# A change to a kernel

A Trainium2 kernel in raw Bass. Each change is traced through the code before it is run; then its result is given, and at the end why.

## The inputs

The reference program's inputs, by name, type and shape:

~~~text
x: float32 [32, 64, 1024]
itok_B_0_15: int32 [32]
itok_B_3_7: int32 [32]
L0_cond_weights: float32 [16, 64, 64]
L0_ffn_weight: float32 [1024, 1024]
L0_ffn_lora_A: float32 [8, 1024, 16]
L0_ffn_lora_B: float32 [8, 16, 1024]
L0_ffn_gw1: float32 [32, 1024]
L0_ffn_gb1: float32 [32]
L0_ffn_ln_gamma: float32 [32]
L0_ffn_ln_beta: float32 [32]
L0_ffn_gw2: float32 [8, 32]
L0_ffn_gb2: float32 [8]
L1_cond_weight: float32 [8, 1024, 1024]
L1_ffn_w_gate: float32 [2752, 1024]
L1_ffn_w_up: float32 [2752, 1024]
L1_ffn_w_down: float32 [1024, 2752]
~~~

## The kernel

This version passes the check below. Parts that the changes do not touch are left out, as marked.

~~~python
from contextlib import ExitStack
import concourse.bass as bass
from concourse import mybir
F32 = mybir.dt.float32
F16 = mybir.dt.float16
I8 = mybir.dt.int8
I32 = mybir.dt.int32
U8 = mybir.dt.uint8
I16 = mybir.dt.int16
ALU = mybir.AluOpType
ACT = mybir.ActivationFunctionType
X = mybir.AxisListType.X
ds = bass.ds
P = 128
NB, SEQ, D = 32, 64, 1024
NTOK = NB * SEQ
NT = NTOK // P
# ... lines 18 to 24 left out
INNER = 2752
# ... lines 26 to 42 left out
NPIECE_G = 16
PIECE_G = INNER * D // P // NPIECE_G
NPIECE = 24
PIECE = -(-2 * INNER * D // P // NPIECE)
F_PERM, F_COND, F_READ, F_WRITE, F_SECOND, F_RANK, F_ADP, F_CUM, F_USED = 0, 32, 64, 84, 104, 124, 144, 152, 160
NFIELD = 161
NXR = 6
NX1 = 3
NSG = 3
NSD = 6
QT = NT // 4
MIXES = {0: (0, 1), 1: (2,), 2: (3,), 3: (4,), 4: (5,), 5: (6, 7), 6: (8,), 7: (9,), 8: (10,), 9: (11, 12), 10: (13,),
         11: (14,), 12: (15,)}
# ... lines 56 to 65 stand in the diff
         10: (14,), 11: (15,), 12: ()}
GATE_STEPS = ((1, 0, 0, True), (3, 3, 2, True), (4, 4, 1, True), (5, 5, 3, True),
              (2, 1, 0, False), (6, 2, 2, False), (0, 6, 3, False))
STEPS = ((1, 0, 0, True), (3, 3, 2, True), (4, 4, 1, True), (5, 5, 3, True),
         (0, 1, 0, False), (6, 2, 2, False), (2, 6, 3, False))
def build_program(nc, x, adapter_id, cond_id, cond_w, w0, lora_a, lora_b, gw1, gb1, ln_g, ln_b, gw2, gb2,
                  w1, w_gate, w_up, w_down, out):
    ctx = ExitStack()
    with ctx:
        def sb(name, shape, dt):
            return ctx.enter_context(nc.sbuf_tensor(name, shape, dt))
        def sem(name):
            return ctx.enter_context(nc.semaphore(name))
# ... lines 79 to 106 left out
        cond_bd = view(region_w, 32, [NT, P], F32)
# ... lines 108 to 110 left out
        stat_gate = [view(region_w, 40 + 5.5 * i, [PIECE_G], F32) for i in range(NSG)]
        gate_prod = [view(region_w, 57, [QT, E, GH], F32)] * 3 + [view(region_q, 48, [QT, E, GH], F32)]
        tmp = view(region_w, 64, [NT, ER + GH], F32)
# ... lines 114 to 120 left out
        stat_in = [view(region_q, 7.25 * i, [PIECE], F32) for i in range(4)] + \
# ... lines 122 to 148 left out
        stat_g = sb("stat_g", [P, NPIECE_G], F32)
        stat_u = sb("stat_u", [P, NPIECE // 2], F32)
        stat_d = sb("stat_d", [P, NPIECE // 2], F32)
# ... lines 152 to 164 left out
        ix_adp_r, ix_key_r, ix_tmp, ix_onehot, ix_adp_b, ix_lt, ix_le, ix_shift, ix_pair, ix_run, ix_upto = \
            [ix_rows[:, i, :] for i in range(11)]
        ix_pair, ix_run, ix_upto = ix_pair[:, 0:NSLOT], ix_run[:, 0:NADP], ix_upto[:, 0:NADP]
        ix_part, ix_adp, ix_cnd, ix_key, ix_rank, ix_adps, ix_adps1, ix_first, ix_since, ix_start, ix_new, \
            ix_before, ix_gm, ix_nxt, ix_used, ix_last = [ix_cols[:, i:i + 1] for i in range(16)]
        ix_v = [ix_cols[:, 16 + i:17 + i] for i in range(4)]
        hid = view(region_w, 74.0, [QT, GH], F32)
        hid2 = view(region_w, 74.5, [QT, GH], F32)
        row = view(region_w, 75.0, [8, NT], F32)
        gts = view(region_w, 76.0, [6, NT, E], F32)
# ... lines 175 to 177 left out
        def q_bank(ic, kind):
            return bank16((6, 7, 6 if isinstance(ic, int) and ic < 3 else 4)[kind])
        def gate_bank(n, s):
            return pair[1][:, H:D] if isinstance(n, int) and n == 0 else pair[0][:, s * H:(s + 1) * H]
        ix_ps = pair[0]
        def bank16(i):
            return pair[i // 2][:, (i % 2) * H:(i % 2 + 1) * H].bitcast(F16)
        ids_loaded = sem("ids_loaded")
        small_loaded = sem("small_loaded")
        gw1_loaded = sem("gw1_loaded")
        lora_loaded = sem("lora_loaded")
        w0_loaded = [sem(f"w0_loaded{i}") for i in range(KC)]
        w_loaded = [sem(f"w_loaded{i}") for i in range(4)]
        x_loaded = [sem(f"x_loaded{i}") for i in range(NXR)]
        cond_loaded = [sem(f"cond_loaded{i}") for i in range(4)]
        consts_ready = sem("consts_ready")
        index_step = sem("index_step")
        index_sorted = sem("index_sorted")
        index_sum = sem("index_sum")
        index_ready = sem("index_ready")
        gw1_transposed = sem("gw1_transposed")
        ag_high = sem("ag_high")
        ag_low = sem("ag_low")
        w0_transposed = sem("w0_transposed")
        w0_high = sem("w0_high")
        w0_low = sem("w0_low")
        w_high = sem("w_high")
        w_low = sem("w_low")
        w_stored = [sem(f"w_stored{i}") for i in range(4)]
        y_done = sem("y_done")
        y_high = sem("y_high")
        y_low = sem("y_low")
        tmp_done = sem("tmp_done")
        tmp_copied = sem("tmp_copied")
        gate_step = sem("gate_step")
        quarter_step = sem("quarter_step")
        var_ready = sem("var_ready")
        gap_ready = sem("gap_ready")
        count_ready = sem("count_ready")
        tmpw_ready = sem("tmpw_ready")
        gate_std = sem("gate_std")
        gate_exp = sem("gate_exp")
        counted = sem("counted")
        tmpw_transposed = sem("tmpw_transposed")
        tmpw_high = sem("tmpw_high")
        tmpw_low = sem("tmpw_low")
        acc_released = sem("acc_released")
        main_done = sem("main_done")
        lora_done = sem("lora_done")
        x1_ready = sem("x1_ready")
        x1_transposed = sem("x1_transposed")
        x1_high = sem("x1_high")
        x1_low = sem("x1_low")
        x1_stored = [sem(f"x1_stored{i}") for i in range(NX1)]
        w1_loaded = sem("w1_loaded")
        piece_loaded = [sem(f"piece_loaded{i}") for i in range(NSD)]
        up_summed = sem("up_summed")
        down_summed = sem("down_summed")
        gate_summed = sem("gate_summed")
        stat_summed = sem("stat_summed")
        stat_step = sem("stat_step")
        mean_done = sem("mean_done")
        scales_ready = sem("scales_ready")
        z_done = sem("z_done")
        z_copied_a = sem("z_copied_a")
        z_copied_v = sem("z_copied_v")
        z_transposed = sem("z_transposed")
        z_high = sem("z_high")
        z_low = sem("z_low")
        slots_done = sem("slots_done")
        wq_loaded = [sem(f"wq_loaded{i}") for i in range(6)]
# ... lines 249 to 295 left out
        def loop(eng, start, end):
            return nc.Fori(start, end, engines=bass.OrderedEngineSet([eng.engine]), hint_back_edge=True)
        def wait_if(eng, sem, n):
            if not isinstance(n, int) or n > 0:
                eng.wait_ge(sem, n)
# ... lines 301 to 307 left out
        def field(eng, at, i, hi, least=0):
            return eng.value_load(ixi[0:1, ds(at + i, 1)], min_val=least, max_val=hi)
        wd_view = w_down.rearrange("(t p) i -> p t i", p=P)
        def load_q(eng, p, h, n, last=False, kinds=range(3)):
            rows, cols = ((IC - 1) * P, LAST) if last else ((p + h * NP) * P, P)
            for kind in kinds:
                if not isinstance(p, int) or n >= 2:
                    eng.wait_ge(q_turned[kind], n - 1)
                if kind < 2:
                    eng.dma_start((wq_gate, wq_up)[kind][h][0:cols, :], (w_gate, w_up)[kind][ds(rows, cols), :])\
                       .then_inc(wq_loaded[2 * kind + h], 16)
                else:
                    eng.dma_start(wq_down[h].rearrange("p (t i) -> p t i", t=KC)[:, :, 0:cols],
                                  wd_view[:, :, ds((p + h * NP - 1) * P + P, cols)]).then_inc(wq_loaded[4 + h], 16)
        gate_flat, up_flat, down_flat = [w.rearrange("a b -> (a b)").rearrange("(p n) -> p n", p=P)
# ... lines 323 to 336 stand in the diff
                          wa[h][:, 1:8, :].rearrange("p a b -> p (a b)")).then_inc(wa_stored[h], 16)
        def store_wb(eng, p):
            eng.wait_ge(wb_ready, p + 1)
            eng.dma_start(wb_dram[:, :, ds(p, 1), :].rearrange("o p a d -> p o (a d)"), wd[:, 0:7, :])\
               .then_inc(wb_stored, 16)
        def bank(s, i):
            return pair[2 * s + i // 2][:, (i % 2) * H:(i % 2 + 1) * H]
        W0_PAIR = (3, 1, 0, 2)
        INDEX_ALL = 7
        FIRST_OPTIONAL = NSLOT - 3
        def stores(r):
            return 32 * (r + 1)
        def gate_pieces(s):
            return len(range(s, NPIECE_G, NSG)) if s < NSG else 0
        def x1_stores(i):
            return 16 * len(range(i, NT, NX1))
        block = ctx.enter_context(nc.Block())
        @block.sync
        def _(sp):
            def load_x(t):
                slot = t % NXR
                wait_if(sp, acc_released, t - NXR + 1)
                b0 = field(sp, F_PERM, 2 * t, NB - 1)
                b1 = field(sp, F_PERM, 2 * t + 1, NB - 1)
                sp.dma_start(x_nat[slot][0:SEQ, :], x_rows[ds(b0 * SEQ, SEQ), :]).then_inc(x_loaded[slot], 16)
                sp.dma_start(x_nat[slot][SEQ:P, :], x_rows[ds(b1 * SEQ, SEQ), :]).then_inc(x_loaded[slot], 16)
            def load_w(row_i, j):
                for q in range(4):
                    if j == 0:
                        sp.wait_ge(w0_transposed, q + 1)
                    else:
                        sp.wait_ge(w_low, 4 * j + q - 3)
                    sp.dma_start(w_nat[q], w1_rows[ds(row_i + (4 * (j % 2) + q) * P, P), :]).then_inc(w_loaded[q], 16)
            def load_sum(p):
                s = p % NSG
                if p < NSG:
                    sp.wait_ge(ag_high, 3)
                    sp.wait_ge(ag_low, 3)
                wait_if(sp, gate_summed, p - NSG + 1)
                sp.dma_start(stat_gate[s], gate_flat[:, p * PIECE_G:(p + 1) * PIECE_G]).then_inc(piece_loaded[s], 16)
            sp.dma_start(ids_row_i, adapter_id.partition_broadcast(NB)).then_inc(ids_loaded, 16)
            sp.dma_start(ids_col_i[:, 0:1], adapter_id.unsqueeze(1)).then_inc(ids_loaded, 16)
            sp.dma_start(ids_col_i[:, 1:2], cond_id.unsqueeze(1)).then_inc(ids_loaded, 16)
            for r in range(0, KC, 2):
                sp.dma_start(w0_nat[r], w0[r * P:(r + 1) * P, :]).then_inc(w0_loaded[r], 16)
            sp.wait_ge(index_ready, 1)
            for t in range(3):
                load_x(t)
            for dst, src in ((g1b[:, :], gb1), (lng[:, :], ln_g), (lnb[:, :], ln_b),
                             (g2w, gw2.rearrange("e h -> (e h)")), (g2b[:, :], gb2)):
                sp.dma_start(dst, src.partition_broadcast(P)).then_inc(small_loaded, 16)
            sp.wait_ge(index_ready, INDEX_ALL)
            used = field(sp, F_USED, 0, NADP)
            for m in range(NT):
                if m == 0:
                    for t in range(3, NXR):
# ... lines 393 to 396 left out
                elif m + NXR - 1 < NT:
                    load_x(m + NXR - 1)
                row_i = field(sp, F_ADP, m // 2, NADP - 1) * D
                if m < 2:
                    load_w(row_i, m)
                else:
                    with sp.If(used > m // 2):
                        load_w(row_i, m)
                for p in SUMS_AT.get(m + 1, ()):
                    load_sum(p)
            def load_rank(r):
                for s in range(2):
# ... lines 409 to 428 stand in the diff
                before = field(sp, F_CUM, r - 2, NSLOT, least=1) if r >= 2 else None
                with sp.If(used > r):
                    sp.wait_ge(w1_loaded, 32 * r)
                    if r >= 2:
# ... lines 433 to 442 stand in the diff
                store_wa(sp, p - 1, 0, 2 * p - 2)
                load_q(sp, p, 1, 2 * p + 1)
                store_wb(sp, p - 1)
                store_wa(sp, p - 1, 1, 2 * p - 1)
            load_q(sp, NP - 1, 0, IC - 2)
            store_wa(sp, NP - 2, 0, IC - 4)
            load_q(sp, NP - 1, 1, IC - 1, last=True)
            store_wb(sp, NP - 2)
            store_wa(sp, NP - 2, 1, IC - 3)
            store_wb(sp, NP - 1)
            def load_products(q, o):
                wait_if(sp, step_done, q - 1)
# ... lines 455 to 509 left out
        def _(pool):
# ... lines 511 to 536 left out
            def low_inter(g, u, s):
                pool.wait_ge(inter_high, g * NP + u + 1)
                pool.tensor_tensor(at(iop[:, 1], u), st[s][:, 0:7], at(iop[:, 0], u), ALU.subtract)\
# ... lines 540 to 546 left out
        def _(pe):
# ... lines 548 to 563 left out
            ix_sum(ix_ps[0:1, 0:NB], ix_part, ix_onehot)
# ... lines 565 to 570 left out
            ix_sum(ix_ps[0:NB, 97:98], ix_lt, ix_start)
            ix_sum(ix_ps[0:NB, 98:99], ix_le, ix_new)
            ix_sum(ix_ps[0:NB, 99:100], ix_shift, ix_adps1)
# ... lines 574 to 587 left out
            def mix(t):
# ... lines 589 to 597 left out
                mm.then_inc(y_done, 1)
# ... lines 599 to 630 left out
            def lora(t):
                if t == 0:
                    pe.wait_ge(tmpw_low, 2)
                elif t == 2:
                    pe.wait_ge(acc_released, NT)
# ... lines 636 to 642 left out
            def turn_x1(t):
                pe.wait_ge(x1_ready, t + 1)
                if t == 0:
                    pe.wait_ge(acc_released, NT - 1)
# ... lines 647 to 649 left out
            for m in range(NT - 1):
# ... lines 651 to 660 left out
                if m == NT - 3:
                    pe.wait_ge(count_ready, 1)
                    pe.wait_ge(tmp_copied, NT)
# ... lines 664 to 666 left out
            pe.wait_ge(y_low, NT)
            for t in range(NT):
# ... lines 669 to 671 left out
            main(NT - 1, (0, 1, 2))
            lora(0)
            main(NT - 1, (3,))
            turn_x1(0)
            lora(1)
            def linear(k, s, turn_at={}, lora_at={}):
                rank = field(pe, F_RANK, k, NADP - 1)
                at = field(pe, F_READ, k, NB * SEQ)
                if k == 0:
                    pe.wait_ge(acc_released, NT)
                if k < 2:
                    pe.wait_ge(x1_ready, k + 1)
                pe.wait_ge(x1_low, min(k + 1, NT))
# ... lines 685 to 752 left out
            pe.wait_ge(x1_ready, NT)
# ... lines 754 to 868 left out
        def _(act):
# ... lines 870 to 875 left out
            def y_part(t):
                act.wait_ge(y_done, t + 1)
# ... lines 878 to 881 left out
                high(tmp[:, t, :], pair[1][:, s * H:s * H + ER + GH], 1.0 / PROD).then_inc(tmp_copied, 1)
            def w_part(j, q):
                act.wait_ge(w_loaded[q], 16 * j + 16)
                wait_if(act, w_stored[q], 16 * j)
                high(w_split[q][:, 0], w_nat[q], WGT_SCALE).then_inc(w_high, 1)
            def store_w(j, q):
                act.wait_ge(w_low, 4 * j + q + 1)
                act.dma_start(w1s_rows[4 * j + q], w_split[q].rearrange("p s i -> p (s i)")).then_inc(w_stored[q], 16)
            def w_step(j):
                for q in range(4):
                    w_part(j, q)
                    if q > 0:
                        store_w(j, q - 1)
                store_w(j, 3)
            def sum_gate(p):
                s = p % NSG
                act.wait_ge(piece_loaded[s], 16 * (p // NSG + 1))
                act.activation(stat_gate[s], stat_gate[s], ACT.Abs, accum_out=stat_g[:, p:p + 1]).then_inc(gate_summed, 1)
            def gate_root(j):
                own = slice(j * QT, (j + 1) * QT)
                act.wait_ge(var_ready, j + 1)
                act.activation(row[:, 2, own], row[:, 1, own], ACT.Sqrt).then_inc(gate_std, 1)
            act.wait_ge(ids_loaded, 48)
            for r in range(1, KC, 2):
                act.dma_start(w0_nat[r], w0[r * P:(r + 1) * P, :]).then_inc(w0_loaded[r], 16)
                if r == 1:
                    act.dma_start(gw1_nat[0:GH, :], gw1).then_inc(gw1_loaded, 16)
            act.dma_start(lora_b_nat, lora_b.rearrange("e r o -> (e r) o")).then_inc(lora_loaded, 16)
            high_w0(0)
            high_w0(1)
            act.wait_ge(gw1_transposed, 1)
            high(ag[:, 0, :, ER:ER + GH], pair[2][:, 0:KC * GH].rearrange("p (k c) -> p k c", k=KC),
# ... lines 914 to 919 left out
            high(ag[:, 0, :, 0:ER], lora_a_nat.rearrange("p k e r -> p k (e r)"), WGT_SCALE).then_inc(ag_high, 1)
            high(lb[:, 0, :], lora_b_nat, WGT_SCALE).then_inc(ag_high, 1)
            used = field(act, F_USED, 0, NADP)
            for m in range(1, NT + 1):
                mixes, gates = MIXES.get(m, ()), GATES.get(m, ())
                for t in mixes[:1]:
                    y_part(t)
                for t in gates[:1]:
                    tmp_part(t)
                for t in mixes[1:]:
                    y_part(t)
                for t in gates[1:]:
                    tmp_part(t)
                if m == NT - 3:
                    gate_root(3)
                    act.wait_ge(gap_ready, 1)
                    act.activation(row[:, 5, :], row[:, 4, :], ACT.Exp).then_inc(gate_exp, 1)
                j = m - 1
                if j < 2:
                    w_step(j)
                else:
                    with act.If(used > j // 2):
                        w_step(j)
                if m - 1 in QUARTER_AT and m - 1 != NT - 3:
# ... lines 944 to 949 stand in the diff
            def store_x1(t):
                act.wait_ge(x1_ready, t + 1)
                act.dma_start(x1_dram[t * P:(t + 1) * P, :], x1_nat[t % NX1]).then_inc(x1_stored[t % NX1], 16)
            def x1_part(t):
                act.wait_ge(x1_transposed, t + 1)
                high(act_t[:, 0, :, t * P:(t + 1) * P], ps8[2], ACT_SCALE).then_inc(x1_high, 1)
            store_x1(0)
            x1_part(0)
            store_x1(1)
            def copy_z(k, s):
                act.wait_ge(z_done, k + 1)
                high(z_nat[s][:, 0:H], pair[s][:, 0:H], 1.0 / PROD).then_inc(z_copied_a, 1)
            def high_z(k):
                d0 = field(act, F_WRITE, k, WRITE_DUMMY * SEQ)
                d1 = field(act, F_SECOND, k, SECOND_DUMMY * SEQ)
# ... lines 965 to 975 stand in the diff
                for t in TURNS[k]:
                    x1_part(t)
                for t in LORAS[k][:-1]:
                    store_x1(t)
                copy_z(k, k % 2)
                for t in LORAS[k][-1:]:
# ... lines 982 to 992 stand in the diff
                    act.wait_ge(down_summed, NPIECE // 2)
                    load_q(act, 0, 0, 0)
                    load_q(act, 0, 1, 1, kinds=(0, 1))
            act.wait_ge(x1_ready, NT)
            load_q(act, 0, 1, 1, kinds=(2,))
            def round_q(n, h, p):
                for kind in ((1, 2), (1, 2, 0))[h]:
                    act.wait_ge(clipped[kind], n + 1)
                    tile = (wq_gate[h], wq_up[h], wq_down[h])[kind]
                    act.activation(tile, tile, ACT.Copy, bias=ROUND, scale=inv[:, kind:kind + 1])\
                       .then_inc(rounded[kind] if kind else rounded_odd, 1)
            def store_q(n, h, p, kinds=(2, 0, 1)):
# ... lines 1005 to 1106 left out
                    high_inter(g, NP - 1, 0)
                if g < NG - 1:
                    high_t(g, 0)
                down(g)
                if g < NG - 1:
                    for k in range(1, KC // 2):
                        high_t(g, k)
        @block.vector
        def _(v):
            ps8 = [p[:, :].rearrange("p (k c) -> p k c", k=KC) for p in pair]
            def low(dst, src, scale, hi):
                return v.scalar_tensor_tensor(out=dst, in0=src, scalar=scale, in1=hi,
                                              op0=ALU.mult, op1=ALU.subtract)
            step = [0]
            def then(instruction):
                step[0] += 1
                instruction.then_inc(index_step, 1)
                v.wait_ge(index_step, step[0])
            def compare(dst, row, column, op, scale=None):
                if scale is None:
                    return v.tensor_scalar(dst, row, column, None, op)
                return v.tensor_scalar(dst, row, column, scale, op, ALU.mult)
            nums = iota[0:NB, :]
            v.wait_ge(consts_ready, 2)
            then(v.tensor_copy(iota[:, :], iota_i[:, :]))
            then(v.tensor_copy(ix_part, part_i[0:NB, :]))
            v.wait_ge(ids_loaded, 48)
            then(v.tensor_copy(ix_adp, ids_col_i[:, 0:1]))
            then(v.tensor_copy(ix_cnd, ids_col_i[:, 1:2]))
            then(v.tensor_copy(ix_adp_r, ids_row_i))
            then(v.scalar_tensor_tensor(out=ix_key_r, in0=ix_adp_r, scalar=float(NB), in1=nums,
                                        op0=ALU.mult, op1=ALU.add))
            then(v.scalar_tensor_tensor(out=ix_key, in0=ix_adp, scalar=float(NB), in1=ix_part,
                                        op0=ALU.mult, op1=ALU.add))
            then(v.tensor_copy(ix_adp_b, ix_adp.broadcast_to([NB, NB])))
            then(compare(ix_tmp, ix_key_r, ix_key, ALU.is_lt))
            then(v.tensor_reduce(ix_rank, ix_tmp, X, ALU.add))
            compare(ix_onehot, nums, ix_rank, ALU.is_equal).then_inc(index_sorted, 1)
            v.tensor_scalar(ix_lt, nums, ix_part, None, ALU.is_gt).then_inc(index_step, 1)
            v.tensor_scalar(ix_le, nums, ix_part, None, ALU.is_ge).then_inc(index_step, 1)
            v.tensor_scalar(ix_shift, nums, 1.0, ix_part, ALU.add, ALU.is_equal).then_inc(index_step, 1)
            step[0] += 3
            v.wait_ge(index_sum, 1)
            v.tensor_copy(ixi[:, 0:F_READ], ix_ps[0:1, 0:2 * NB]).then_inc(index_ready, 1)
            then(v.tensor_copy(ix_adps, ix_ps[0:NB, 96:97]))
            then(v.tensor_scalar(ix_adps1, ix_adps, 1.0, None, ALU.add))
            then(compare(ix_tmp, ix_ps[0:NB, 64:96], ix_adps, ALU.is_lt))
            then(v.tensor_reduce(ix_first, ix_tmp, X, ALU.add))
            then(v.tensor_tensor(ix_since, ix_part, ix_first, ALU.subtract))
            then(v.tensor_copy(odd_i, ix_since))
            then(v.tensor_scalar(odd_i, odd_i, 1, None, ALU.bitwise_and))
            then(v.tensor_copy(ix_start, odd_i))
            then(v.tensor_scalar(ix_start, ix_start, -1.0, 1.0, ALU.mult, ALU.add))
            v.tensor_scalar(ix_new, ix_since, 0.0, None, ALU.is_equal).then_inc(index_sorted, 1)
            v.wait_ge(index_sum, 2)
            then(v.tensor_copy(ix_before, ix_ps[0:NB, 97:98]))
            then(v.tensor_scalar(ix_gm, ix_ps[0:NB, 98:99], -1.0, None, ALU.add))
            then(v.tensor_tensor(ix_nxt, ix_ps[0:NB, 99:100], ix_adps1, ALU.is_equal))
            then(v.tensor_copy(ix_used, ix_ps[0:NB, 100:101]))
            then(v.tensor_scalar(ix_last, ix_used, -1.0, None, ALU.add))
            then(v.tensor_scalar(ix_v[0], ix_part, float(SEQ), float(-READ_DUMMY * SEQ), ALU.mult, ALU.add))
            then(v.tensor_scalar(ix_v[1], ix_part, float(SEQ), float(-WRITE_DUMMY * SEQ), ALU.mult, ALU.add))
            then(v.tensor_scalar(ix_v[2], ix_part, float(SEQ), float((1 - SECOND_DUMMY) * SEQ), ALU.mult, ALU.add))
            then(v.tensor_tensor(ix_v[2], ix_v[2], ix_nxt, ALU.mult))
            then(v.tensor_tensor(ix_v[3], ix_gm, ix_last, ALU.subtract))
            then(compare(ix_pair, nums[:, 0:NSLOT], ix_before, ALU.is_equal, ix_start))
            then(compare(ix_run, nums[:, 0:NADP], ix_gm, ALU.is_equal, ix_new))
            compare(ix_upto, nums[:, 0:NADP], ix_gm, ALU.is_ge, ix_start).then_inc(index_sorted, 1)
# ... lines 1175 to 1182 left out
                v.wait_ge(w0_high, r + 1)
                low(w0_t[:, r, 1], ps8[W0_PAIR[r % 4]], WGT_SCALE, w0_t[:, r, 0]).then_inc(w0_low, 1)
            def low_y(t):
                v.wait_ge(y_high, t + 1)
                low(act_t[:, 1, :, t * P:(t + 1) * P], ps8[0], ACT_SCALE, act_t[:, 0, :, t * P:(t + 1) * P])\
                    .then_inc(y_low, 1)
            def w_step(j):
                for q in range(4):
                    v.wait_ge(w_high, 4 * j + q + 1)
                    low(w_split[q][:, 1], w_nat[q], WGT_SCALE, w_split[q][:, 0]).then_inc(w_low, 1)
            def main_part(t):
                slot = t % NXR
                v.wait_ge(main_done, t + 1)
                v.wait_ge(tmp_done, t + 1)
                v.scalar_tensor_tensor(out=x1p(t), in0=rows_of(pair[2 + t % 2][:, :]), scalar=1.0 / PROD,
                                       in1=rows_of(x_nat[slot]), op0=ALU.mult, op1=ALU.add).then_inc(acc_released, 1)
            count = [0]
            def gthen(instruction):
                count[0] += 1
                instruction.then_inc(gate_step, 1)
                v.wait_ge(gate_step, count[0])
            def per_channel(a, n=NT):
                return a.unsqueeze(1).broadcast_to([P, n, a.shape[1]])
            def per_token(a, n):
                return a.unsqueeze(2).broadcast_to([P, a.shape[1], n])
            total, var, std, rstd, gap, ex, p1, p2 = [row[:, i, :] for i in range(8)]
            gt, one1, one2, gl, is_top, wgt = [gts[:, i] for i in range(6)]
            hd = hid[:, :, :]
            g2 = g2w[:, :].rearrange("p (e h) -> p e h", e=E)
            def quarter_mean(j):
                own = slice(j * QT, (j + 1) * QT)
                if j == 0:
                    v.wait_ge(small_loaded, 80)
                else:
                    v.wait_ge(quarter_step, (QT + 1) * j)
                v.wait_ge(tmp_copied, QT * (j + 1))
                gthen(v.tensor_tensor(hd, tmp[:, own, ER:ER + GH], per_channel(g1b[:, :], QT), ALU.add))
                gthen(v.tensor_reduce(total[:, own], hd, X, ALU.add))
                gthen(v.tensor_scalar(total[:, own], total[:, own], 1.0 / GH, None, ALU.mult))
                gthen(v.tensor_tensor(hd, hd, per_token(total[:, own], GH), ALU.subtract))
                gthen(v.tensor_tensor(hid2, hd, hd, ALU.mult))
                gthen(v.tensor_reduce(var[:, own], hid2, X, ALU.add))
                v.tensor_scalar(var[:, own], var[:, own], 1.0 / GH, LN_EPS, ALU.mult, ALU.add).then_inc(var_ready, 1)
            def quarter_prod(j):
                own = slice(j * QT, (j + 1) * QT)
                r_, g_ = rstd[:, own], gap[:, own]
                v.wait_ge(gate_std, j + 1)
# ... lines 1230 to 1235 left out
                gthen(v.tensor_tensor(hd, hd, per_channel(lng[:, :], QT), ALU.mult))
                gthen(v.tensor_tensor(hd, hd, per_channel(lnb[:, :], QT), ALU.add))
                gthen(v.tensor_scalar(hd, hd, 0.0, None, ALU.max))
                for tt in range(QT):
                    v.tensor_tensor(gate_prod[j][:, tt], hid[:, tt, :].unsqueeze(1).broadcast_to([P, E, GH]),
                                    g2, ALU.mult).then_inc(quarter_step, 1)
            def quarter_top(j):
                own = slice(j * QT, (j + 1) * QT)
                v.wait_ge(quarter_step, (QT + 1) * j + QT)
                gthen(v.tensor_reduce(gt[:, own], gate_prod[j], X, ALU.add))
                gthen(v.tensor_tensor(gt[:, own], gt[:, own], per_channel(g2b[:, :], QT), ALU.add))
                def choose(top, one):
                    gthen(v.tensor_reduce(top, gt[:, own], X, ALU.max))
                    gthen(v.tensor_tensor(is_top[:, own], gt[:, own], per_token(top, E), ALU.is_equal))
                    gthen(v.scalar_tensor_tensor(out=gl[:, own], in0=is_top[:, own], scalar=-float(E),
                                                 in1=per_channel(iota[:, 0:E], QT), op0=ALU.mult, op1=ALU.add))
                    gthen(v.tensor_reduce(total[:, own], gl[:, own], X, ALU.min))
                    gthen(v.tensor_tensor(one, gl[:, own], per_token(total[:, own], E), ALU.is_equal))
                choose(p1[:, own], one1[:, own])
                gthen(v.scalar_tensor_tensor(out=gt[:, own], in0=one1[:, own], scalar=-3.0e38, in1=gt[:, own],
                                             op0=ALU.mult, op1=ALU.add))
                choose(p2[:, own], one2[:, own])
                v.tensor_copy(hid2[0:1, 0, 0:1], hid[0:1, 0, 0:1]).then_inc(quarter_step, 1)
            def gate_weights():
                v.tensor_tensor(gap, p2, p1, ALU.subtract).then_inc(gap_ready, 1)
                gthen(v.tensor_reduce(cnt[:, 0, :], one1.rearrange("p t e -> p e t"), X, ALU.add))
                v.tensor_reduce(cnt[:, 1, :], one2.rearrange("p t e -> p e t"), X, ALU.add).then_inc(count_ready, 1)
                v.wait_ge(gate_exp, 1)
                gthen(v.tensor_scalar(p1, ex, 1.0, None, ALU.add))
                gthen(v.reciprocal(p1, p1))
                gthen(v.tensor_tensor(p2, ex, p1, ALU.mult))
                gthen(v.tensor_tensor(one1, one1, per_token(p1, E), ALU.mult))
                gthen(v.tensor_tensor(one2, one2, per_token(p2, E), ALU.mult))
            def weigh():
                v.wait_ge(counted, 1)
                gthen(v.tensor_scalar(okay[:, :, :], pair[1][:, 0:2 * E].rearrange("p (a b) -> p a b", a=2),
                                      float(CAPACITY), None, ALU.is_le))
                gthen(v.tensor_tensor(one1, one1, per_channel(okay[:, 0, :]), ALU.mult))
                gthen(v.tensor_tensor(one2, one2, per_channel(okay[:, 1, :]), ALU.mult))
                gthen(v.tensor_tensor(wgt, one1, one2, ALU.add))
                for e in range(E):
                    ins = v.tensor_tensor(tmp[:, :, e * R:(e + 1) * R], tmp[:, :, e * R:(e + 1) * R],
                                          wgt[:, :, e].unsqueeze(2).broadcast_to([P, NT, R]), ALU.mult)
                ins.then_inc(tmpw_ready, 1)
# ... lines 1280 to 1305 left out
            for m in range(1, NT):
                for t in MIXES.get(m, ()):
                    low_y(t)
                if m != NT - 2:
                    main_part(m - 1)
                if m == NT - 1:
                    break
                if m == NT - 3:
# ... lines 1314 to 1316 left out
                    gate_weights()
                if m == NT - 2:
                    weigh()
                    main_part(m - 1)
                j = m - 1
                if j < 2:
                    w_step(j)
                else:
                    with v.If(used > j // 2):
                        w_step(j)
                for q, part in enumerate((quarter_mean, quarter_prod, quarter_top)):
                    if m - q in QUARTER_AT and m - q != NT - 3:
                        part(QUARTER_AT[m - q])
# ... lines 1330 to 1335 stand in the diff
                    .then_inc(tmpw_low, 1)
            x1_sum(0)
            main_part(NT - 1)
            low_x1(0)
            x1_sum(1)
            v.wait_ge(gate_summed, NPIECE_G)
            v.tensor_reduce(ssum[:, 0:1], stat_g[:, :], X, ALU.add).then_inc(stat_summed, 1)
            def copy_z(k, s):
                v.wait_ge(z_done, k + 1)
                v.tensor_scalar(z_nat[s][:, H:D], pair[s][:, H:D], 1.0 / PROD, None, ALU.mult).then_inc(z_copied_v, 1)
            def low_z(k, last=False):
                d0 = field(v, F_WRITE, k, WRITE_DUMMY * SEQ)
                d1 = field(v, F_SECOND, k, SECOND_DUMMY * SEQ)
                v.wait_ge(z_high, k + 1)
# ... lines 1350 to 1360 stand in the diff
                for t in TURNS[k]:
                    low_x1(t)
                for t in LORAS[k][:-1]:
                    x1_sum(t)
                copy_z(k, k % 2)
                for t in LORAS[k][-1:]:
                    x1_sum(t)
                if k > 0:
                    low_z(k - 1)
                if k == max(PIECES_AT):
                    v.wait_ge(up_summed, NPIECE // 2)
                    v.wait_ge(down_summed, NPIECE // 2)
                    v.tensor_reduce(ssum[:, 1:2], stat_u[:, :], X, ALU.add).then_inc(stat_summed, 1)
                    v.tensor_reduce(ssum[:, 2:3], stat_d[:, :], X, ALU.add).then_inc(stat_summed, 1)
# ... lines 1375 to 1388 left out
            def turn_b(p):
                v.wait_ge(q_out[2], 2 * p + 2)
                v.tensor_tensor(wd[:, 3], wd[:, 7], wd[:, 0], ALU.subtract).then_inc(wb_step, 1)
                v.tensor_tensor(wd[:, 5], wd[:, 2], wd[:, 7], ALU.subtract).then_inc(wb_step, 1)
# ... lines 1393 to 1395 left out
                v.tensor_tensor(wd[:, 6], wd[:, 1], wd[:, 4], ALU.subtract).then_inc(wb_ready, 1)
            def low_inter(u, s):
                v.wait_ge(inter_high, u + 1)
                v.tensor_tensor(at(iop[:, 1], u), st[s][:, 0:7], at(iop[:, 0], u), ALU.subtract).then_inc(inter_low, 1)
            def turn_a(n, h):
# ... lines 1401 to 1404 left out
                v.tensor_tensor(t[:, 6], t[:, 2], t[:, 0], ALU.subtract).then_inc(wa_step, 1)
                v.wait_ge(wa_step, 3 * n + 2)
                v.tensor_tensor(t[:, 5], t[:, 4], t[:, 2], ALU.subtract).then_inc(wa_step, 1)
                v.wait_ge(wa_step, 3 * n + 3)
                v.tensor_tensor(t[:, 7], t[:, 3], t[:, 5], ALU.subtract).then_inc(wa_ready, 1)
            def inter_sums(s, steps):
                t = st[s]
                v.tensor_tensor(t[:, 3], t[:, 7], t[:, 2], ALU.add).then_inc(st_step, 1)
                v.tensor_tensor(t[:, 5], t[:, 1], t[:, 7], ALU.subtract).then_inc(st_step, 1)
                v.wait_ge(st_step, steps + 2)
                v.tensor_tensor(t[:, 4], t[:, 3], t[:, 1], ALU.subtract).then_inc(st_step, 1)
                v.wait_ge(st_step, steps + 3)
                v.tensor_tensor(t[:, 6], t[:, 0], t[:, 4], ALU.subtract).then_inc(st_ready, 1)
# ... lines 1418 to 1461 left out
            def turn_t(g, k):
# ... lines 1463 to 1468 left out
                v.tensor_tensor(t32[:, 0], z12, z11, ALU.subtract).then_inc(t_step, 1)
                v.tensor_tensor(t32[:, 2], z22, z12, ALU.subtract).then_inc(t_step, 1)
# ... lines 1471 to 1473 left out
                v.tensor_tensor(t32[:, 3], z21, t32[:, 1], ALU.subtract).then_inc(t_ready, 1)
                v.wait_ge(t_high, n + 1)
                own = slice(g * GRP, (g + 1) * GRP)
                v.tensor_tensor(act_t[:, 1, k::4, own], t32[:, :, :].rearrange("p (q a) c -> p q (a c)", q=2),
                                act_t[:, 0, k::4, own], ALU.subtract).then_inc(t_low, 1)
# ... lines 1479 to 1618 left out
~~~

## The check

Each version is built for the chip and then run in the instruction-level simulator with its race detector on. The run must end, and the outputs must be finite and agree with the reference within bounds. A version can fail by a data race, a semaphore race, a deadlock, NaN or inf, wrong values, a read of memory that it has not written, or a refusal by the build. The simulator fills memory that was never written with NaN and refuses most reads of bytes that still belong to an earlier tile.

## Change 1, to the kernel above

~~~diff
--- before.py
+++ after.py
@@ -56,10 +56,10 @@
 GATES = {1: (0, 1), 2: (2,), 3: (3,), 4: (4,), 5: (5, 6), 6: (7,), 7: (8,), 8: (9,), 9: (10, 11), 10: (12,), 11: (13,),
          12: (14,), 13: (15,)}
 QUARTER_AT = {4: 0, 7: 1, 10: 2, 13: 3}
-SUMS_AT = {**{m: (m - 1,) for m in range(1, 11)}, 11: (10, 11), 12: (12, 13), 13: (14, 15)}
+SUMS_AT = {**{m: (m - 1,) for m in range(1, 11)}, 11: (10, 11, 12), 12: (13, 14, 15)}
 LAST_TURN = 12
 CHUNK_AT = 9
-PIECES_AT = {0: range(0, 4), 1: range(4, 6), 2: range(6, 8), 4: range(8, 12), 6: range(12, 18), 9: range(18, 24)}
+PIECES_AT = {0: range(4, 8), 1: range(8, 10), 3: range(10, 16), 6: range(16, 22), 9: range(22, 24)}
 TURNS = {**{k: (k + 1,) for k in range(4)}, 4: (5, 6), 5: (7,), 6: (8,), 7: (9,), 8: (10, 11), 9: (12,), 10: (13,),
          11: (14,), 12: (15,)}
 LORAS = {**{k: (k + 2,) for k in range(3)}, 3: (5, 6), 4: (7,), 5: (8,), 6: (9,), 7: (10, 11), 8: (12,), 9: (13,),
@@ -323,14 +323,17 @@
                                          for w in (w_gate, w_up, w_down)]
         def piece_cols(p):
             return p // 2 * PIECE, min(PIECE, INNER * D // P - p // 2 * PIECE)
+        def piece_slot(p):
+            return p if p < 4 else (p - 4) % NSD
         def load_piece(eng, p):
             at_p, n = piece_cols(p)
-            if p >= NSD:
-                eng.wait_ge((up_summed, down_summed)[p % 2], (p - NSD) // 2 + 1)
-            eng.dma_start(stat_in[p % NSD][:, 0:n], (up_flat, down_flat)[p % 2][:, at_p:at_p + n])\
-               .then_inc(piece_loaded[p % NSD], 16)
+            s = piece_slot(p)
+            if 4 <= p < 8 or p >= 10:
+                eng.wait_ge((up_summed, down_summed)[p % 2], (p - (4 if p < 8 else NSD)) // 2 + 1)
+            eng.dma_start(stat_in[s][:, 0:n], (up_flat, down_flat)[p % 2][:, at_p:at_p + n]).then_inc(piece_loaded[s], 16)
         def piece_count(p):
-            return 16 * (gate_pieces(p % NSD) + p // NSD + 1)
+            s = piece_slot(p)
+            return 16 * (gate_pieces(s) + len([o for o in range(p + 1) if piece_slot(o) == s]))
         def store_wa(eng, p, h, n):
             eng.wait_ge(wa_ready, n + 1)
             eng.dma_start(wa_dram[ds(p, 1), :, h].rearrange("a p n -> (a p) n"),
@@ -409,20 +412,22 @@
                     sp.dma_start_transpose(w1_t[:, (r + 1) % 2, s],
                                            w1s_dram[r].rearrange("o p n -> (o p) n")[:, s * D:(s + 1) * D])\
                       .then_inc(w1_loaded, 16)
-            sp.wait_ge(y_done, NT)
-            sp.wait_ge(quarter_step, 3 * (QT + 1))
-            sp.wait_ge(gate_summed, NPIECE_G)
             for s in range(4):
                 sp.wait_ge(w_stored[s], stores(0))
-            load_rank(0)
             for r in range(1, NADP):
                 with sp.If(used > r):
                     for s in range(4):
                         sp.wait_ge(w_stored[s], stores(r))
             for p in range(4):
                 load_piece(sp, p)
+            sp.wait_ge(y_done, NT)
+            sp.wait_ge(quarter_step, 3 * (QT + 1))
+            sp.wait_ge(gate_summed, NPIECE_G)
+            load_rank(0)
+            for p in range(4, 8):
+                load_piece(sp, p)
             sp.wait_ge(tmpw_transposed, 2)
-            for p in range(4, 6):
+            for p in range(8, 10):
                 load_piece(sp, p)
             sp.wait_ge(main_done, NT)
             for r in range(1, NADP):
@@ -433,10 +438,10 @@
                         sp.wait_ge(z_done, before)
                     load_rank(r)
                 if r == 1:
-                    for p in range(6, 12):
+                    for p in range(10, 16):
                         load_piece(sp, p)
                 if r == 2:
-                    for p in range(12, 14):
+                    for p in range(16, 22):
                         load_piece(sp, p)
             with sp.Fori(1, NP - 1) as p:
                 load_q(sp, p, 0, 2 * p)
@@ -944,6 +949,13 @@
                     gate_root(QUARTER_AT[m - 1])
                 for p in SUMS_AT.get(m, ()):
                     sum_gate(p)
+            def sum_up(p):
+                at_p, n = piece_cols(p)
+                act.wait_ge(piece_loaded[piece_slot(p)], piece_count(p))
+                act.activation(stat_in[piece_slot(p)][:, 0:n], stat_in[piece_slot(p)][:, 0:n], ACT.Abs,
+                               accum_out=stat_u[:, p // 2:p // 2 + 1]).then_inc(up_summed, 1)
+            for p in (0, 2):
+                sum_up(p)
             for i in range(2):
                 act.wait_ge(tmpw_transposed, i + 1)
                 high(tmpw_t[:, 0, i * D:(i + 1) * D], pair[i][:, :], 1.0).then_inc(tmpw_high, 1)
@@ -965,11 +977,6 @@
                 act.wait_ge(z_transposed, k + 1)
                 high(act_t[:, 0, :, ds(d0, SEQ)], ps8[2][:, :, 0:SEQ], ACT_SCALE)
                 high(act_t[:, 0, :, ds(d1, SEQ)], ps8[2][:, :, SEQ:P], ACT_SCALE).then_inc(z_high, 1)
-            def sum_up(p):
-                at_p, n = piece_cols(p)
-                act.wait_ge(piece_loaded[p % NSD], piece_count(p))
-                act.activation(stat_in[p % NSD][:, 0:n], stat_in[p % NSD][:, 0:n], ACT.Abs,
-                               accum_out=stat_u[:, p // 2:p // 2 + 1]).then_inc(up_summed, 1)
             for k in range(LAST_TURN + 1):
                 for p in PIECES_AT.get(k, ())[::2]:
                     sum_up(p)
@@ -982,11 +989,8 @@
                     store_x1(t)
                 if k > 0:
                     high_z(k - 1)
-                if k == 4:
-                    for p in range(14, 18):
-                        load_piece(act, p)
                 if k == 6:
-                    for p in range(18, NPIECE):
+                    for p in range(22, NPIECE):
                         load_piece(act, p)
                 if k == CHUNK_AT:
                     act.wait_ge(up_summed, NPIECE // 2)
@@ -1330,6 +1334,13 @@
             with v.If(used > NADP - 1):
                 w_step(NT - 2)
                 w_step(NT - 1)
+            def sum_down(p):
+                at_p, n = piece_cols(p)
+                v.wait_ge(piece_loaded[piece_slot(p)], piece_count(p))
+                v.tensor_reduce(stat_d[:, p // 2:p // 2 + 1], stat_in[piece_slot(p)][:, 0:n], X, ALU.add,
+                                apply_absolute_value=True).then_inc(down_summed, 1)
+            for p in (1, 3):
+                sum_down(p)
             for i in range(2):
                 v.wait_ge(tmpw_high, i + 1)
                 low(tmpw_t[:, 1, i * D:(i + 1) * D], pair[i][:, :], 1.0, tmpw_t[:, 0, i * D:(i + 1) * D])\
@@ -1350,11 +1361,6 @@
                 low(act_t[:, 1, :, ds(d0, SEQ)], ps8[2][:, :, 0:SEQ], ACT_SCALE, act_t[:, 0, :, ds(d0, SEQ)])
                 low(act_t[:, 1, :, ds(d1, SEQ)], ps8[2][:, :, SEQ:P], ACT_SCALE, act_t[:, 0, :, ds(d1, SEQ)])\
                     .then_inc(z_low, 1)
-            def sum_down(p):
-                at_p, n = piece_cols(p)
-                v.wait_ge(piece_loaded[p % NSD], piece_count(p))
-                v.tensor_reduce(stat_d[:, p // 2:p // 2 + 1], stat_in[p % NSD][:, 0:n], X, ALU.add,
-                                apply_absolute_value=True).then_inc(down_summed, 1)
             for k in range(LAST_TURN + 1):
                 for p in PIECES_AT.get(k, ())[1::2]:
                     sum_down(p)
~~~

### Trace

1. The diff, hunk by hunk.
 - `SUMS_AT`: gate pieces 12 to 15 move one step earlier (stat_gate, piece_loaded[0..2], gate_summed).
 - `PIECES_AT`: pieces 0 to 3 drop out, and the rest are regrouped.
 - `piece_slot`, `load_piece`, `piece_count`: a new slot map over the six stat_in buffers, with new reuse waits and counts.
 - SP tail: pieces 0 to 3 go ahead of the y_done, quarter_step and gate_summed waits and of `load_rank(0)`. Pieces 4 to 7 and 8, 9 follow. Groups 10 to 15 (r=1) and 16 to 21 (r=2) come later.
 - ACT: `sum_up` is defined earlier and runs for 0, 2 before tmpw. ACT now loads only pieces 22, 23, at k=6.
 - DVE: `sum_down` is defined earlier and runs for 1, 3 before tmpw.

2. Gate schedule. SP m=10 runs load_sum(10), (11), (12), with the last waiting gate_summed >= 10 (p-3+1). ACT reaches 10 with sum 9 at its m=10. SP m=11 loads 13, 14, 15, waiting for 11, 12, 13. ACT supplies those at m=11 by summing 10, 11, 12, all loaded already. ACT m=12 sums 13, 14, 15. Each load_sum follows that step's load_w in SP order, so w_step(10) and w_step(11) have their input. There is no cycle, and 16 sums still occur.

3. Slot map. Pieces 0..3 use slots 0..3; 4..9 use 0..5; 10..15 use 0..5; 16..21 use 0..5; 22, 23 use 0, 1. PIECE = ceil(44032/24) = 1835 floats, 7340 bytes, inside the 7.25 KiB stride (7424 bytes).
 Reuse waits:
 - p=4: up >= 1, piece 0 done. p=5: down >= 1, piece 1. p=6 and 7: >= 2, pieces 2 and 3.
 - p=8, 9: first use of slots 4, 5, no reuse wait needed. They keep `tmpw_transposed` >= 2, the wait those slots had before.
 - p=10: up >= 3, pieces 0, 2, 4 done. p=15: down >= 5, piece 9. p=16: up >= 6, piece 10. p=22: up >= 9, piece 16. p=23: down >= 9, piece 17.
 Each wait names the slot's previous owner.

4. Counts. Slot 0 had six gate pieces (0, 3, 6, 9, 12, 15), so piece 0 expects 16*7 = 112, piece 4 expects 128, piece 10 expects 144 and piece 22 expects 176. Slot 1 had five, so piece 1 expects 96. Slot 3 had none, so piece 3 expects 16. `len([...])` counts the same owners. stat_u receives columns 0..11: 0, 2 early, 4, 6 at k=0, 8 at k=1, 10, 12, 14 at k=3, 16, 18, 20 at k=6, 22 at k=9. That is 12 increments, matching `NPIECE // 2`. The down side is symmetric.

5. Memory of the early pieces. Do pieces 0..3 land on something y_done, quarter_step or gate_summed protected? They use region_q from 0 to 29 KiB. cond_bd is at region_w 32 to 40, stat_gate at region_w 40 to 56.5, and gate_prod[0..2] at region_w 57. The three waits cover exactly those, and 3*(QT+1)=15 is the end of quarter 2. gate_prod[3] is at region_q 48, above 29. The waits thus fit `load_rank(0)`, still behind them, and its target w1_t index 1. The w_stored waits stay ahead of pieces 0..3, including those for r = 1..7 under `used > r`. The full region_q layout is in left-out lines; no printed view conflicts.

6. Semaphore sharing. Can piece 0's DMA meet a gate wait? ACT's sum_gate(15) waits piece_loaded[0] >= 96, and gate piece 15 supplies the last 16. Piece 0 adds 16 to the same semaphore and is no longer behind `gate_summed, NPIECE_G`. The Trainium skill's DMA page warns that two DMAs in flight on one semaphore can satisfy a wait early. What else orders them? SP first waits `w_stored[s] >= stores(0)` = 32, meaning j=0, 1 stored, ACT m=2. That does not suffice alone.
 Under `used > r` SP waits 32*(r+1). `v.If(used > NADP - 1)` around steps 14 and 15 gives NADP = 8. With used = 8 the last wait is 256, which needs stores of j=14 and 15. ACT issues those at m=15, 16, after its sums at m=12. With used = 7 the wait is 224, needing j=12, 13, ACT m=13, 14, again after sum_gate(15). So ACT has passed all gate waits before piece 0 is issued.

7. The remaining case is used <= 6. Then the last wait is at most 192, j=11, whose stores ACT issues at m=12 before sums 13, 14, 15. SP could issue pieces 0, 1, 2 with gate pieces 15, 13, 14 unsummed on the same semaphores: a semaphore race. It depends on adapter_id. Thirty-two ids spread evenly at random over eight adapters almost always use seven or eight, but the check's inputs are not printed. The fault is real for skewed ids and absent for full use.

8. Deadlock at the early sums. ACT's sum_up(0), (2) stand after all its w_steps, and DVE's sum_down(1), (3) after w_step(15). SP's pieces 0..3 need only those stores. SP's later y_done and quarter_step(15) are supplied before this point. Pieces 4..7 need only the early sums, and tmpw follows them on ACT and DVE. This closes.

9. Loop sums. ACT and DVE at k=0 need 4..7 and at k=1 need 8, 9, all issued before rank 1. At k=3 they need 10..15, issued after rank 1. p=15 waits for piece 9, summed at k=1 start, so ranks 0 and 1 suffice. Pieces 16..21 follow rank 2 and wait for piece 15, summed at the start of k=3 before copy_z(3). Slot 3 may need rank 3, but the sums at k=3 precede it and need only z up to k=2. At k=6 pieces 16..21 need the r=2 step, whose `z_done >= before` wait may be long for a crowded first adapter. The old k=6 group (12 to 17) also hung on r=2, and the PE lines that decide such skew are left out.

10. ACT at k=6 loads 22, 23 after summing 16, 18, 20 itself. The wait for piece 17 is met by DVE's k=6 sums, which need nothing from ACT beyond earlier steps. At k=9 both engines sum 22, 23 before the waits for 12, and `load_q` stays behind those. `max(PIECES_AT)` remains 9.

11. Operands. The moved activation writes in place with accum_out to its own column. The moved tensor_reduce reads SBUF with a free-axis add. Both are unchanged forms, and the definitions precede every use. Nothing here invites a build refusal.

12. Weighing. Slots, counts, reuse waits and order close. The riskiest new access is piece 0's increment on piece_loaded[0] ahead of the gate_summed wait. For seven or eight used adapters `sp.wait_ge(w_stored[s], stores(r))` closes it; for six or fewer it is a semaphore race. With typical ids the forecast is a pass, with the semaphore race as the main alternative.

Verdict before the run: it passes the check (chance of passing: 66 in 100).

### Result

The version failed with a semaphore race.

~~~text
SemaphoreRace: Activation (I-16282) waits for semaphore $172 piece_loaded1 >= 80, which can be met by SP (I-1179) (incremented it to 80) and also by SP (I-1429) (incremented it to 96): on hardware the wait may pass after either.
~~~

## Trying a fix

Step 7 found this fault. Activation's `piece_loaded1 >= 80` is `sum_gate(13)`; SP I-1179 is likely gate piece 13 and I-1429 weight piece 1. A repair can order pieces 0 to 2 after every gate sum for any `used`; moving only the `gate_summed` wait does so.

~~~diff
--- before.py
+++ after.py
@@ -419,9 +419,9 @@
                     for s in range(4):
                         sp.wait_ge(w_stored[s], stores(r))
+            sp.wait_ge(gate_summed, NPIECE_G)
             for p in range(4):
                 load_piece(sp, p)
             sp.wait_ge(y_done, NT)
             sp.wait_ge(quarter_step, 3 * (QT + 1))
-            sp.wait_ge(gate_summed, NPIECE_G)
             load_rank(0)
             for p in range(4, 8):
~~~

`gate_summed >= 16` follows all gate waits on `piece_loaded[0..2]`, so pieces 0 to 2 can no longer meet them. SP has issued all sixteen gate loads before this wait, and ACT sums them by m=12, so no cycle arises. Pieces 0 to 3 still precede `y_done`, `quarter_step` and `load_rank(0)`. What remains is a left-out tenant of region_q that those two waits guarded, or the `z_done` wait before pieces 16 to 21; both look unlikely. Chance of passing: 82 in 100.

The patched version passed the check.

The pass bears out that the moved wait cures the shared-count fault; the patched version was not run on a chip. The check reported no clash in region_q, but the layout of that region is in left-out lines, so its safety rests on the run alone. That pieces 0 to 3 "still precede" `y_done` is true of the lines only: ACT's `y_part(15)` waits for `y_done >= 16` at m=12, before gate sums 13 to 15, so `gate_summed >= 16` already implies that wait. The pass therefore tells nothing about a tenant that `y_done` guarded. It gives up any overlap of pieces 0 to 3 with the last gate sums. Piece 3, on slot 3 without gate pieces, did not need that order for its semaphore; whether its bytes in region_q need it cannot be read from the printed lines.

## Why change 1 failed

The DMA page of the Trainium skill gives the rule: two DMAs in flight on one semaphore can fill a count early. An increment that a wait does not count is safe when it is ordered after the wait, or after the increments that the wait counts. With six or fewer adapters in use, piece 1's increment is ordered after neither. Before the change `sp.wait_ge(gate_summed, NPIECE_G)` gave it for every input. A chip can be harmed: partial increments from piece 1 could pass the wait while piece 13 is still landing in `stat_gate[1]`, giving a wrong sum.

The trace in hindsight. Steps 6 and 7 found the race. Steps 7 and 12 went wrong in weighing it. "Thirty-two ids spread evenly at random over eight adapters almost always use seven or eight" is true of such ids, but that the check's ids are of that kind is an assumption that no printed line supports, and it carried the forecast to a pass. By the orders in steps 6 and 7, the reported race implies that the run used six adapters or fewer; the ids themselves are not printed.

The printed code showed that the order left by `with sp.If(used > r):` depends on data, while the removed order was unconditional. The patched version restores that order ahead of the early pieces.

Step 5 judged the moved waits by memory alone; step 6 supplied the semaphore use they also guarded. Step 1 misread `SUMS_AT`: gate pieces 12, 14 and 15 move one step earlier, but piece 13 stays at step 12. The counts in step 4 and the reuse waits in step 3 recount correctly.

To carry over. When a DMA is moved ahead of a wait, check every earlier wait on the semaphore it increments, as well as the buffers. An order supplied only inside a data-dependent `If` holds only for the inputs that take the branch, so the other inputs that still issue the DMA and the wait need an order of their own.
